# A change to a kernel

A Trainium2 kernel in raw Bass. Each change is traced through the code before it is run; then its result is given, and at the end why.

## The inputs

From the reference program:

~~~python
kernel_name = 'mk_gnn_preln_d2_gnn_r8_b52c8a'
~~~

The reference program's inputs, by name, type and shape:

~~~text
x: float32 [6250, 128]
src: int32 [106250]
dst: int32 [106250]
edge_attr_128: float32 [106250, 128]
edge_weight: float32 [106250]
L0_gnn_W_msg: float32 [384, 128]
L0_gnn_W_self: float32 [128, 128]
L1_gnn_W1_l: float32 [128, 128]
L1_gnn_b1_l: float32 [128]
L1_gnn_W1_r: float32 [128, 128]
L1_gnn_W2_l: float32 [128, 128]
L1_gnn_b2_l: float32 [128]
L1_gnn_W2_r: float32 [128, 128]
~~~

## The kernel

This version passes the check below. Parts that the changes do not touch are left out, as marked.

~~~python
from contextlib import ExitStack
import numpy as np
import concourse.bass as bass
from concourse import mybir
from concourse.alu_op_type import AluOpType as ALU
F32 = mybir.dt.float32
I32 = mybir.dt.int32
F32R = mybir.dt.float32r
BF16 = mybir.dt.bfloat16
U8 = mybir.dt.uint8
ACT = mybir.ActivationFunctionType
AX = mybir.AxisListType
N = 6250
E = 106250
D = 128
NB = 49
NP = NB * 128
NT = 831
EP = NT * 128
NV = 277
PADN = 6252
LEADW = 64
FAR = 30000
NWC = 13
NCAND = 18
NG = 70
EPS = 1e-5
ND = 3
NPR = 7
NCOV = 6
NU = 3
NK = 4
NDG = 2
NVS = 2
VB = 8
BG = 38
BM = 34
NPQ = 6
KW = BM // 4
NKW = 13 - KW
PARTS = ((0, 7), (7, NWC))
NMW = 32 * (NB - BM)
START0 = 0
G0 = 1
GE = 6
SUB = 8
LEAD = 1
GAPS = (5, 5, 6, 4, 4, 6)
EVERY = 3
SPACE = 3
WM = 2.2
MEND = 30
UC = 0.37
UF = 0.3
PACE = 12
NX = (5, 4)
AHEAD = 3
NDEN = 27
KPAD = 83424
START1 = 4
# ... lines 61 to 67 stand in the diff
    "gather_sum.dve": -8, "split.dve": 2, "gather_sum.pe": 1, "give.act": -1,
    "gather1.act": -2, "gather.dve": 1, "give_r.dve": -2, "gather_sum.act": -1, "gather1.pe": -1,
    "give.pe": 1,
}
QG = 7
NJ = 4
NR = 3
def spread(n):
    f = min(max(n / N, 0.0), 1.0)
    return 6.0 * (2 * 50000 * f * (1 - f)) ** 0.5 + 60
def node_span(e0, e1):
    lo = 0
    while lo < N and 17 * (lo + 1) + spread(lo + 1) <= e0:
        lo += 1
    hi = lo
    while hi < NP and 17 * hi - spread(hi) <= e1:
        hi += 1
    return lo, hi
def cover_blocks():
    out = []
    for g in range(NG):
        lo, hi = node_span(1536 * g, min(1536 * g + 1535, EP - 1))
        hi = min(hi, PADN + 4)
        out.append((lo // 128, min((hi + 127) // 128, NB)))
    out[-1] = (out[-1][0], NB)
    return out
def cand_start(w):
    return int(min(max((68 * w - 996) // 128, 0), NT - NCAND))
CI, CIO, CI32, CP, CP32, CDUM, CTHR, CN0, CT0, CLB, CUB, CC1, CC2 = np.cumsum(
    [0, 128, 128, 32, 1, 1, 1, NWC, 2 * NWC, NWC, 1, 1, NWC]).tolist()
NCON = CC2 + NWC
KA, KB, KF, KL, KG, KH, KC = np.cumsum([0, 832, 831, 3, 3, 1, 1]).tolist()
NIDX = 2 * NT + NV + NG
NCHK = KC + NWC * NCAND
def constants():
    p = np.arange(128)
    c = np.zeros((128, NCON), np.float32)
    c[:, CI:CI + 128] = np.eye(128)
    c[:, CIO:CIO + 128] = np.arange(128)
    c[:, CI32:CI32 + 32] = np.arange(32)
    c[:, CP] = p
    c[:, CP32] = p % 32
    c[:, CDUM] = NP + p
    cov = cover_blocks()
    c[:, CLB] = 0
    c[:, CUB] = NP
    for g, (a, b) in enumerate(cov):
        c[g, CLB] = 128 * a
        c[g, CUB] = 128 * b - 1
    for k in range(NWC):
        w = 128 * k + p
        t0 = np.array([cand_start(v) for v in w])
        c[:, CTHR + k] = 4 * w + 2
        c[:, CN0 + 2 * k] = 4 * w
        c[:, CN0 + 2 * k + 1] = 4 * w + 2
        c[:, CT0 + k] = t0
        c[:, CC1 + k] = np.where(t0 == 0, 0, 1)
        c[:, CC2 + k] = np.where(t0 == NT - NCAND, NCAND, NCAND - 1)
    return c
def layout(x, src, dst, ea, ew, wm, ws, w1l, b1, w1r, w2l, b2, w2r):
    pad = EP - E
    srcp = np.concatenate([src, np.zeros(pad, np.int32)])
    dstp = np.concatenate([dst, np.full(pad // 2, PADN, np.int32), np.full(pad - pad // 2, PADN + 2, np.int32)])
    ewp = np.concatenate([ew, np.zeros(pad, np.float32)])
    dstf = np.concatenate([dstp, np.full(256, FAR, np.int32)])
    srcf = np.concatenate([srcp, np.zeros(256, np.int32)])
    ewf = np.concatenate([ewp, np.zeros(256, np.float32)])
    srcl, dstl, ewl = [np.concatenate([np.full(LEADW, v, a.dtype), a]) for a, v in ((srcf, 0), (dstf, FAR), (ewf, 0))]
    def fold(a):
        return np.ascontiguousarray(a.reshape(NV, 128, 3).transpose(1, 0, 2).reshape(128, NT))
    p = np.arange(128)
    chk = np.zeros((128, NCHK), np.int32)
    chk[:, KA:KA + 832] = dstf[(NT * p)[:, None] + np.arange(832)[None]]
    chk[:, KB:KB + 831] = dstf[(NT * p)[:, None] + LEADW + np.arange(831)[None]]
    v = np.minimum(3 * p[:, None] + np.arange(3)[None], NV - 1)
    chk[:, KF:KF + 3] = dstp[384 * v]
    chk[:, KL:KL + 3] = dstp[384 * v + 383]
    g = np.minimum(p, NG - 1)
    chk[:, KG] = dstp[1536 * g]
    chk[:, KH] = dstp[np.minimum(1536 * g + 1535, EP - 1)]
# ... lines 148 to 157 left out
    return {
# ... lines 159 to 169 left out
        "bia": np.ascontiguousarray(np.broadcast_to(np.concatenate([b1, b2])[None], (128, 2 * D))),
    }
def build(nc, A, out):
# ... lines 173 to 175 left out
    def sem(name):
        return ctx.enter_context(nc.semaphore(name))
# ... lines 178 to 190 left out
    with ctx:
        ps = [ctx.enter_context(nc.psum_tensor(f"ps{i}", [128, 512], F32)) for i in range(4)]
        pc = ctx.enter_context(nc.psum_tensor("pc", [128, 4, 512], F32))
# ... lines 194 to 208 left out
        ident = con[:, CI:CI + 128]
# ... lines 210 to 220 left out
        OH = sb("OH", [128, 2, NCOV, 128], F32)
# ... lines 222 to 229 left out
        H = sb("H", [128, NB, D], F32)
# ... lines 231 to 306 left out
        s_go = {k: sem("s_go_" + k) for k in ("sp", "act", "dve", "pe", "pool")}
# ... lines 308 to 331 left out
        def common_dve(e):
# ... lines 333 to 338 left out
            link(e, e.tensor_tensor(cnd[:, :, :], cand, thr.unsqueeze(2).broadcast_to([128, NWC, NCAND]), ALU.is_lt))
# ... lines 340 to 357 left out
            def stats(c):
                i = c % 2
                e.wait_ge(s_xc[c], 16)
                for b in range(7):
                    last = e.bn_stats(st[:, i, b, :], H[:, 7 * c + b, :])
                link(e, last)
                for b in range(7):
                    last = e.bn_aggr(mv[:, i, b, :], st[:, i, b, :])
                link(e, last)
# ... lines 367 to 379 left out
            def positions(part):
                k0, k1 = PARTS[part]
                n = k1 - k0
                e.wait_ge(s_rf[part], 16 * n)
                link(e, e.tensor_tensor(rcm[:, k0:k1, :], rows[:, k0:k1, :],
                                        thr[:, k0:k1].unsqueeze(2).broadcast_to([128, n, 128]), ALU.is_lt))
                link(e, e.tensor_reduce(cnt[:, k0:k1], rcm[:, k0:k1, :], AX.X, ALU.add))
                link(e, e.scalar_tensor_tensor(c1f[:, k0:k1], c1f[:, k0:k1], 128.0, cnt[:, k0:k1], ALU.mult, ALU.add))
                if part == 0:
                    e.tensor_scalar(pos[:, k0:k1], c1f[:, k0:k1], 2.0, None, ALU.mult).then_inc(s_pos, 1)
                else:
                    e.tensor_scalar(pos[:, k0:KW], c1f[:, k0:KW], 2.0, None, ALU.mult)
# ... lines 392 to 402 left out
        def common_act(e):
# ... lines 404 to 406 left out
            def apply(c):
                e.wait_ge(s_rs, c + 1)
                for b in range(7):
                    last = e.activation(H[:, 7 * c + b, :], H[:, 7 * c + b, :], ACT.Relu,
                                        bias=nm[:, c % 2, b:b + 1], scale=rs[:, c % 2, b:b + 1])
                last.then_inc(s_ln, 1)
# ... lines 413 to 420 left out
        def common_pool(e):
            e.wait_ge(s_c1, 1)
            for part, (k0, k1) in enumerate(PARTS):
                for k in range(k0, k1):
# ... lines 425 to 443 left out
        def turns():
# ... lines 445 to 450 left out
            def edge_steps(table, acc, width, first):
# ... lines 452 to 458 left out
                steps = [("sp", turn), ("pool", gather)]
                if first:
                    steps += [
                        ("sp", lambda e, t: e.dma_start(swt[:, :], rows_of(A["eww"], t))),
                        ("sp", lambda e, t: e.dma_start(sR[:, 128:256], rows_of(A["ea"], t))),
# ... lines 464 to 467 left out
                steps += [
                    ("dve", lambda e, t: e.tensor_copy(sdf[:, :], sdt[:, 1:2])),
                    ("dve", lambda e, t: e.tensor_scalar(sdg[:, :], ident, sdf[:, 0:1], None, ALU.mult)),
# ... lines 471 to 485 left out
            def flip(o, t):
                return ("pe", lambda e, b: e.transpose(ps[2][:, 128 * o:128 * o + 128], t, ident))
# ... lines 488 to 490 left out
            load = lambda dst, t: ("sp", lambda e, b: e.dma_start(dst, rows_of(t, b)))
            store = lambda t, srct: ("sp", lambda e, b: e.dma_start(rows_of(t, b), srct))
# ... lines 493 to 530 left out
            last = sage(s2_d, g2_d, 6) + [
# ... lines 532 to 541 left out
            return [
# ... lines 543 to 545 left out
                loop(NB, *mix),
                loop(NT, *edge_steps(g1_d, s1_d, 128, False)),
                loop(NB, *sage(s1_d, g1_d, 4), dve(lambda e: e.tensor_scalar(sy[:, :], sy[:, :], 0.0, None, ALU.max)),
                     store(g2_d, sy[:, :])),
                loop(NT, *edge_steps(g2_d, s2_d, 128, False)),
                loop(NB - 1, *last, store(out, sy[:, :])),
                once(*[(en, lambda e, b, f=f: f(e, NB - 1)) for en, f in last],
                     ("sp", lambda e, b: e.dma_start(out[128 * (NB - 1):N, :], sy[0:rest, :]))),
            ]
        def general(me):
            def run(e):
                if me in ("sp", "pool"):
                    e.wait_ge(s_hst, 16 * 7)
                if me == "pool":
                    e.wait_ge(s_wf, 16 * NWC)
                if me == "pe":
                    e.wait_ge(s_lw, 32)
                if me == "dve":
                    e.wait_ge(s_wf, 16 * NWC)
                    e.wait_ge(s_ln, 7)
                    e.wait_ge(s_lw, 32)
                groups = turns()
                def body(g, n, steps, i):
                    for s, (who, f) in enumerate(steps):
                        if who == me:
                            if g + s:
                                e.wait_ge(s_go[me], 16)
                                e.sem_clear(s_go[me])
                            ins = f(e, i)
                            if who == "pool":
                                ins.then_inc(s_pd[g], 16)
                                own = sum(w == "pool" for w, _ in steps)
                                nth = sum(w == "pool" for w, _ in steps[:s + 1])
                                e.wait_ge(s_pd[g], i * (16 * own) + 16 * nth)
                                e.sem_inc(s_go[steps[(s + 1) % len(steps)][0]], 16)
                            elif s + 1 < len(steps):
                                ins.then_inc(s_go[steps[s + 1][0]], 16)
                            elif n == 1:
                                ins.then_inc(s_go[groups[g + 1][1][0][0] if g + 1 < len(groups) else "sp"], 16)
                            else:
                                ins.then_inc(s_go[steps[0][0]], 16)
                for g, (n, steps) in enumerate(groups):
                    if any(who == me for who, _ in steps):
                        if n == 1:
                            body(g, n, steps, 0)
                        else:
                            with e.Fori(0, n) as i:
                                body(g, n, steps, i)
                    if n > 1 and steps[0][0] == me and groups[g + 1][1][0][0] != me:
                        e.wait_ge(s_go[me], 16)
                        e.sem_clear(s_go[me])
                        e.sem_inc(s_go[groups[g + 1][1][0][0]], 16)
                if me == "sp":
                    e.wait_ge(s_go[me], 16)
            return run
        tasks = []
        nt = [0]
        def task(name, **parts):
            for who, part in parts.items():
                for i, f in enumerate(part if isinstance(part, list) else [part]):
                    tasks.append((nt[0] + lag.get(name + "." + who, 0) + i * lag.get(name, 0), who, f))
        def tick():
            nt[0] += 1
        lag = dict(LAG)
        cover = cover_blocks()
        first = [min(g for g in range(NG) if cover[g][0] <= b < cover[g][1]) for b in range(NB)]
        final = [max(g for g in range(NG) if cover[g][0] <= b < cover[g][1]) for b in range(NB)]
        assert max(final[b] - first[b] + 1 for b in range(NB)) <= NCOV
        NGP = final[BM - 1] + 1
        GQ0 = first[BM]
        NGQ = NG - GQ0
        thr = con[:, CTHR:CTHR + NWC]
        s_ga = [sem(f"s_ga{i}") for i in range(ND)]
        s_ea = [sem(f"s_ea{i}") for i in range(ND)]
        s_eq = [sem(f"s_eq{i}") for i in range(2)]
        s_xt = [sem(f"s_xt{i}") for i in range(3)]
        s_xs = [sem(f"s_xs{i}") for i in range(3)]
        s_cs = [sem(f"s_cs{i}") for i in range(2)]
        s_gs = [sem(f"s_gs{i}") for i in range(3)]
        s_rr = [sem(f"s_rr{i}") for i in range(2)]
        s_one, s_sw, s_p1, s_pe, s_oh, s_p2, s_ab, s_tr, s_tb, s_li0, s_rd, s_x1, s_q2, s_r2 = [
            sem(n) for n in ("s_one", "s_sw", "s_p1", "s_pe", "s_oh", "s_p2", "s_ab", "s_tr", "s_tb", "s_li0", "s_rd",
                             "s_x1", "s_q2", "s_r2")]
        s_iv, s_tab, s_tt, s_te, s_cn, s_cr, s_jr, s_cm, s_ce, s_sq1, s_q1, s_qe, s_mm = [
            sem(n) for n in ("s_iv", "s_tab", "s_tt", "s_te", "s_cn", "s_cr", "s_jr", "s_cm", "s_ce", "s_sq1", "s_q1",
                             "s_qe", "s_mm")]
        s_t1, s_t2, s_t4, s_t5, s_t6, s_t7 = [sem(f"s_t{i}") for i in (1, 2, 4, 5, 6, 7)]
        s_h, s_pt, s_pv, s_pr, s_pq = [sem(n) for n in ("s_h", "s_pt", "s_pv", "s_pr", "s_pq")]
        reader = {}
        def hand(bank, reads, value):
            before = reader.get(bank)
            reader[bank] = (reads, value)
            def wait(e):
                if before:
                    e.wait_ge(*before)
            return wait
        def group_tiles(g):
            return min(12, NT - 12 * g)
        def stored(e, ring, turns_):
            n = len(ring)
            for k in range(n):
                mine = [m for m in turns_ if m % n == k]
                if mine:
                    e.wait_ge(ring[k], 16 * (max(mine) // n + 1))
        def slots(e):
            e.wait_ge(s_li, 48)
            base = dix[:, NT:NT + NV]
            e.tensor_tensor(drel[:, :].rearrange("p (v j) -> p v j", j=3),
                            dix[:, 0:NT].rearrange("p (v j) -> p v j", j=3),
                            base.unsqueeze(2).broadcast_to([128, NV, 3]), ALU.subtract)
            e.tensor_scalar(rowid[:, :], dix[:, NT + NV:NT + NV + NG], con[:, CP32:CP32 + 1], None, ALU.add)
            link(e, e.tensor_copy(i128[:, :], iota))
            e.tensor_copy(ps[3][:, 0:64], i128[:, :].bitcast(F32))
            e.memset(Dq[:, :, :, 128:129], 1.0)
            link(e, e.memset(Dt[:, :, :, 256:257], 1.0))
            e.sem_inc(s_one, 1)
        def windows(e):
            e.wait_ge(s_wf, 16 * NWC)
            def field(c, out, f):
                f(out[:, 0:KW, :], winr[:, :, :, c], 0)
                link(e, f(out[:, KW:NWC, :], wewr[:, :, :, c], KW))
            def halves(t):
                return t.rearrange("p k (h s) -> p k h s", h=2)
            node0 = con[:, CN0:CN0 + 2 * NWC].rearrange("p (k h) -> p k h", h=2)
            field(1, wdl, lambda o, t, k: e.tensor_tensor(
                halves(o), halves(t),
                node0[:, k:k + o.shape[1], :].unsqueeze(3).broadcast_to([128, o.shape[1], 2, 64]), ALU.subtract))
            field(0, rows, lambda o, t, k: e.tensor_scalar(o, t, 7, None, ALU.arith_shift_right))
            link(e, e.scalar_tensor_tensor(wky[:, :, :], wdl[:, :, :], -1.0, wdl[:, :, :], ALU.add, ALU.mult))
            link(e, e.scalar_tensor_tensor(rcm[:, :, :], wky[:, :, :], 512.0, rows[:, :, :], ALU.mult, ALU.add))
            link(e, e.scalar_tensor_tensor(rcm[:, :, :], wdl[:, :, :], float(NB), rcm[:, :, :], ALU.mult, ALU.add))
            field(0, rows, lambda o, t, k: e.tensor_scalar(o, t, 127, None, ALU.bitwise_and))
            link(e, e.tensor_copy(wky[:, :, :], rows[:, :, :]))
            e.sem_inc(s_tab, 1)
        def node_counts(e):
            here = rows[:, :, 0:64].bitcast(F32)
            for j in range(4):
                h = 64 * (j // 2)
                link(e, e.tensor_scalar(here, wdl[:, :, h:h + 64], float(j % 2), None, ALU.is_equal))
                link(e, e.tensor_reduce(cnq[:, :, j], here, AX.X, ALU.add))
            e.sem_inc(s_cn, 1)
        def cnt_out(e):
            e.wait_ge(s_cn, 1)
            e.dma_start(cnt_d.rearrange("(k p j) o -> p k (j o)", p=128, j=4), cnq).then_inc(s_cr, 16)
            e.wait_ge(s_cr, 16)
            e.dma_start(cn49, cnt_d[0:NP, :].rearrange("(b p) o -> b (p o)", p=128)).then_inc(s_cr, 16)
        def flip_tables(i):
# ... lines 693 to 711 stand in the diff
            def pe(e):
                bank(e)
                for k in range(NKW):
                    a, z = max(32 * BM - 128 * (KW + k), 0), min(32 * NB - 128 * (KW + k), 128)
                    o = 128 * (KW + k) + a - 32 * BM
                    last = e.transpose(ps[2][:, o:o + z - a], wewr[a:z, k, :, 2].bitcast(F32), ident[a:z, a:z])
                last.then_inc(s_tt, 1)
            def dve(e):
                T = [128, NMW, 2]
                e.wait_ge(s_tt, 9)
                link(e, e.tensor_copy(wp[:, 0, :, :], ps[2][:, 0:NMW].unsqueeze(2).broadcast_to(T)))
                link(e, e.tensor_tensor(wre[:, :], ps[2][:, 0:NMW], wp[:, 0, :, 0], ALU.subtract))
                e.sem_inc(s_te, 1)
                link(e, e.tensor_copy(wp[:, 1, :, :], wre[:, :].unsqueeze(2).broadcast_to(T)))
                link(e, e.tensor_tensor(wre[:, :], wre[:, :], wp[:, 1, :, 0], ALU.subtract))
                link(e, e.tensor_copy(wp[:, 2, :, :], wre[:, :].unsqueeze(2).broadcast_to(T)))
            task("flip_weights", pe=pe, dve=dve)
        def flip_counts():
            bank = hand(2, s_iv, 1)
            def pe(e):
                e.wait_ge(s_cr, 32)
                bank(e)
                e.transpose(ps[2][:, 0:NB], cn49, ident[0:NB, 0:NB]).then_inc(s_tt, 1)
            def dve(e):
                e.wait_ge(s_tt, 10)
                link(e, e.tensor_scalar(invc[:, :], ps[2][:, 0:NB], 1.0, None, ALU.max))
                e.sem_inc(s_iv, 1)
                link(e, e.reciprocal(invc[:, :], invc[:, :]))
            task("flip_counts", pe=pe, dve=dve)
        def edge_rows(e, dst, s, g, sems):
            for v in range(group_tiles(g) // 3):
                e0 = 1536 * g + 384 * v
                e.dma_start(dst[:, s, 3 * v:3 * v + 3, :],
                            A["ea"][e0:e0 + 384, :].rearrange("(p j) f -> p j f", j=3)).then_inc(sems[s], 16)
        def slot_weights(e, S, s, g):
            n = group_tiles(g)
            T = [128, n, 32]
            link(e, e.tensor_tensor(S[:, s, 0:n, :], con[:, CI32:CI32 + 32].unsqueeze(1).broadcast_to(T),
                                    drel[:, 12 * g:12 * g + n].unsqueeze(2).broadcast_to(T), ALU.is_equal))
            return e.tensor_tensor(S[:, s, 0:n, :], S[:, s, 0:n, :],
                                   ew[:, 12 * g:12 * g + n].unsqueeze(2).broadcast_to(T), ALU.mult)
        def load_group(g):
            s = g % ND
            def sp(e):
                if g >= ND:
                    e.wait_ge(s_p1, g - ND + 1)
                edge_rows(e, Dt[:, :, :, 128:256], s, g, s_ea)
            def pool(e):
                if g == 0:
                    e.wait_ge(s_hst, 16 * 7)
                    e.wait_ge(s_li, 48)
                if g >= ND:
                    e.wait_ge(s_p1, g - ND + 1)
                for t in range(group_tiles(g)):
                    c = 12 * g + t
                    e.indirect_dma_start(Dt[:, s, t, 0:128], None, h_d, bass.IndirectOffsetOnAxis(idx[:, c:c + 1], 0))\
                        .then_inc(s_ga[s], 16)
            def dve(e):
                if g >= ND:
                    e.wait_ge(s_p1, g - ND + 1)
                slot_weights(e, Sw, s, g).then_inc(s_sw, 1)
            task("load_group", sp=sp, pool=pool, dve=dve)
        def level1(g):
            s = g % ND
            nw = group_tiles(g) // 3
            bank = hand(0, s_pe, g + 1)
            def pe(e):
                if g == 0:
                    e.wait_ge(s_one, 1)
                e.wait_ge(s_ga[s], 192 * (g // ND) + 16 * group_tiles(g))
                e.wait_ge(s_ea[s], 64 * (g // ND) + 16 * nw)
                e.wait_ge(s_sw, g + 1)
                bank(e)
                for j in range(3):
                    for i in range(nw):
                        t = 3 * i + j
                        last = e.matmul(ps[0][32 * i:32 * i + 32, 0:257], Sw[:, s, t, :], Dt[:, s, t, :],
                                        start=(j == 0), stop=(j == 2), skip_group_check=True)
                last.then_inc(s_p1, 1)
            def act(e):
                e.wait_ge(s_p1, g + 1)
                gone = [b for b in range(BM) if first[b] <= g - NPR]
                if gone:
                    assert all(final[b] < g for b in gone)
                    e.wait_ge(s_p2, seq[gone[-1]] + 1)
                e.activation(Pt[0:32 * nw, g % NPR, :], ps[0][0:32 * nw, 0:257], ACT.Copy).then_inc(s_pe, 1)
            task("level1", pe=pe, act=act)
        def load_q(x):
            s = x % 2
            def sp(e):
                if x >= 2:
                    e.wait_ge(s_q1, x - 1)
                edge_rows(e, Dq[:, :, :, 0:128], s, GQ0 + x, s_eq)
            def dve(e):
                if x >= 2:
                    e.wait_ge(s_q1, x - 1)
                slot_weights(e, Sq, s, GQ0 + x).then_inc(s_sq1, 1)
            task("load_q", sp=sp, dve=dve)
        def level1_q(x):
# ... lines 811 to 813 left out
            bank = hand(0, s_qe, x + 1)
            def pe(e):
                e.wait_ge(s_eq[s], 64 * (x // 2) + 16 * nw)
                e.wait_ge(s_sq1, x + 1)
                bank(e)
                for j in range(3):
                    for i in range(nw):
                        t = 3 * i + j
                        last = e.matmul(ps[0][32 * i:32 * i + 32, 0:129], Sq[:, s, t, :], Dq[:, s, t, :],
                                        start=(j == 0), stop=(j == 2), skip_group_check=True)
                last.then_inc(s_q1, 1)
            def act(e):
                e.wait_ge(s_q1, x + 1)
# ... lines 827 to 830 left out
                e.activation(Pq[0:32 * nw, x % NPQ, :], ps[0][0:32 * nw, 0:129], ACT.Copy).then_inc(s_qe, 1)
            task("level1_q", pe=pe, act=act)
        seq = {}
        def block_sum(b):
# ... lines 835 to 837 left out
            bank = hand(1, s_ab, n + 1)
# ... lines 839 to 841 left out
            def dve(e):
                if n >= 2:
                    e.wait_ge(s_p2, n - 1)
                for i, g in enumerate(gs):
                    r = rows_in(g)
                    last = e.tensor_scalar(OH[0:r, n % 2, i, :], iota[0:r, :], 128.0 * b, rowid[0:r, g:g + 1],
                                           ALU.add, ALU.is_equal)
                last.then_inc(s_oh, 1)
            def pe(e):
# ... lines 851 to 853 left out
                else:
                    e.wait_ge(s_qe, final[b] - GQ0 + 1)
                bank(e)
                for i, g in enumerate(gs):
                    r = rows_in(g)
                    rhs = Pt[0:r, g % NPR, :] if b < BM else Pq[0:r, (g - GQ0) % NPQ, :]
                    last = e.matmul(ps[1][:, 0:width], OH[0:r, n % 2, i, :], rhs, start=(i == 0),
                                    stop=(i == len(gs) - 1))
                last.then_inc(s_p2, 1)
            def act(e):
# ... lines 864 to 867 left out
                e.activation(AB[:, n % 2, off:257], ps[1][:, 0:width], ACT.Copy).then_inc(s_ab, 1)
            def sp(e):
# ... lines 870 to 872 left out
            task("block_sum", dve=dve, pe=pe, act=act, sp=sp)
        flipped = set()
        def block_flip(b):
            flipped.add(b)
            n = seq[b]
            bank = hand(1, s_tb, n + 1)
            if b >= BM:
                hand(2, s_tb, n + 1)
            def pe(e):
# ... lines 882 to 884 left out
                bank(e)
                for o, t in enumerate((AB[:, n % 2, 0:128], AB[:, n % 2, 128:256], H[:, b, :])):
                    if o or b < BM:
                        last = e.transpose(ps[1][:, 128 * o:128 * o + 128], t, ident)
                last.then_inc(s_tr, 1)
            def act(e):
                if n >= 2:
                    e.wait_ge(s_li0, n - 1)
                if b >= BM:
                    e.wait_ge(s_mm, 7 * (b - BM + 1))
                    e.activation(Tb[:, n % 2, 0:128].rearrange("p (w h d) -> p w h d", h=2, d=2), in_order(ps[2][:, 0:128]),
                                 ACT.Copy)
                    e.wait_ge(s_tr, n + 1)
                    e.activation(Tb[:, n % 2, 128:384], ps[1][:, 128:384], ACT.Copy).then_inc(s_tb, 1)
                else:
                    e.wait_ge(s_tr, n + 1)
                    e.activation(Tb[:, n % 2, :], ps[1][:, 0:384], ACT.Copy).then_inc(s_tb, 1)
            task("block_flip", pe=pe, act=act)
        def block_mix(b):
            n = seq[b]
            i = n % 2
            bank = hand(0, s_rd, n + 1)
            def pe(e):
# ... lines 908 to 910 left out
                bank(e)
# ... lines 912 to 936 left out
            def sp(e):
# ... lines 938 to 946 left out
            task("block_mix", pe=pe, dve=[product, add, moments, variance], sp=[sp], act=[act])
# ... lines 948 to 982 left out
        def give(L, b):
            m = len(turn_of)
            turn_of[L, b] = m
            bank = hand(1, s_pv, m + 1)
            def pe(e):
                e.wait_ge(s_h, m + 1)
                bank(e)
                e.transpose(ps[1][:, 384:512], ht[:, m % 3, :], ident).then_inc(s_pt, 1)
            def act(e):
# ... lines 992 to 996 left out
                e.activation(hT[:, m % 2, :], ps[1][:, 384:512], ACT.Copy).then_inc(s_pv, 1)
            task("give", pe=pe, act=act)
        def give_r(L, b):
            m = turn_of[L, b]
            o = (0, 2)[L]
            bank = hand(o, s_pq, m + 1)
            def pe(e):
                e.wait_ge(s_pv, m + 1)
                bank(e)
# ... lines 1006 to 1012 left out
            def sp(e):
                e.wait_ge(s_pq, m + 1)
                e.dma_start((r1_d, r2_d)[L][128 * b:128 * b + 128, :], rt[:, m % 2, :]).then_inc(s_rr[m % 2], 16)
            task("give_r", pe=pe, dve=dve, sp=sp)
# ... lines 1017 to 1027 left out
        def every(t, n):
            t = t.rearrange("p (c two) -> p c two", two=2)
            return t.unsqueeze(1).broadcast_to([128, n, t.shape[1], 2])
        def each(t, n):
            return t.unsqueeze(2).broadcast_to([128, t.shape[1], n, 2])
        def hot(i):
            k, mine = octs[i]
            def dve(e):
                if i == 0:
                    e.wait_ge(s_te, 8)
                R = Rt[:, i // 2 % NR, :, :]
                if i % 2 == 0:
                    if i >= 2 * NR:
                        e.wait_ge(s_cm, 2 * (i - 2 * NR + 2))
                    link(e, e.tensor_tensor(pairs(R), every(ip[:, 0:128], 16), each(remT[:, 8 * k:8 * k + 16, :], 64),
                                            ALU.is_equal))
                if i >= NJ:
                    e.wait_ge(s_cm, 2 * (i - NJ + 1))
# ... lines 1046 to 1048 left out
                if mine:
                    m = k - 4 * BM
                    link(e, found)
                    if m >= 2:
                        e.wait_ge(s_cm, 2 * (octs.index((k - 2, True)) + 1))
# ... lines 1054 to 1059 left out
                found.then_inc(s_jr, 1)
            task("hot", dve=dve)
        def count(t):
# ... lines 1063 to 1067 left out
            def pe(e):
                e.wait_ge(s_jr, i + 1)
                if t >= 2:
                    e.wait_ge(s_ce, t - 1)
                for j in range(4):
# ... lines 1073 to 1076 left out
                    for a, J in enumerate(products):
                        for h in range(2):
                            slot = slice(64 * h, 64 * h + 64)
                            to = pc[:, 2 * (t % 2) + h, 128 * j:128 * j + 128].rearrange("p (d q) -> p d q", d=2)
                            last = e.matmul(to[:, :, 0:NB], Rt[slot, i // 2 % NR, w + 8 * (i % 2), :],
                                            J[slot, :].rearrange("p (d q) -> p d q", d=2),
                                            start=(a == 0), stop=(a == len(products) - 1))
                last.then_inc(s_cm, 1)
            def act(e):
                if i % 4 == 0 and not mine and n >= 2:
                    e.wait_ge(s_cs[n % 2], 16 * (n // 2))
                e.wait_ge(s_cm, t + 1)
                if mine and b > BM:
                    e.wait_ge(s_mm, 7 * (b - BM))
                o = 16 * (k % 4) + 8 * v
                dst = (Mt if mine else Cb[:, n % 2, :, :]).rearrange("p q (h c) -> p h q c", h=2)[:, :, :, o:o + 8]
                src = pc[:, 2 * (t % 2):2 * (t % 2) + 2, :].rearrange("p h (c q) -> p h q c", c=8)[:, :, 0:NB, :]
                e.activation(dst, src, ACT.Copy).then_inc(s_ce, 1)
            def sp(e):
                e.wait_ge(s_ce, t + 1)
                e.dma_start(c_d[b], Cb[:, n % 2, :, :]).then_inc(s_cs[n % 2], 16)
            if i % 4 == 3 and v == 1 and not mine:
                task("count", pe=pe, act=act, sp=sp)
            else:
                task("count", pe=pe, act=act)
# ... lines 1102 to 1104 left out
        def weigh(b, j):
            bank = hand(2, s_iv, 1) if j == 0 else None
            def pe(e):
                if j == 0:
                    bank(e)
                    e.wait_ge(s_ce, 2 * (octs.index((4 * b + 3, True)) + 1))
                    if b == BM:
                        e.wait_ge(s_ln, 7)
                for q in range(7 * j, 7 * j + 7):
                    last = e.matmul(ps[2][:, 0:128], H[:, q, :], Mt[:, q, :], start=(q == 0), stop=(q == NB - 1))
                last.then_inc(s_mm, 1)
# ... lines 1116 to 1156 left out
        unit_nth = [unit_by[:t + 1].count(unit_by[t]) for t in range(4 * NI)]
        def unit_done(e, t):
            e.wait_ge(s_kv if unit_by[t] == "dve" else s_ka, unit_nth[t])
        def load_counts(i):
            qg = q_group(i)
            bs = chunk_of(i)
            def sp(e):
# ... lines 1164 to 1171 left out
            task("load_counts", sp=sp)
        def cast(t):
# ... lines 1174 to 1176 left out
            def go(e):
                if t < NK:
                    e.wait_ge(s_mm, 7 * (NB - BM))
                    e.wait_ge(s_q1, NGQ)
# ... lines 1181 to 1185 left out
                src = Ut[:, i % NU, 0:n, q0:q1, :].rearrange("p b q d -> p q b d")
                if unit_by[t] == "dve":
                    e.tensor_copy(dst, src).then_inc(s_kv, 1)
                else:
                    e.activation(dst, src, ACT.Copy).then_inc(s_ka, 1)
            task("cast", **{unit_by[t]: go})
        def split_load(L, x):
            n = 7 * L + x
            j = QO[L][x]
            def sp(e):
                if n == 0:
                    all_counts(e)
                    e.wait_ge(s_q1, NGQ)
# ... lines 1199 to 1203 left out
            task("split_load", sp=sp)
        def split(L, x):
# ... lines 1206 to 1208 left out
            def free(e):
                e.wait_ge(s_s7[n % 2], 16 * (n // 2 + 1))
                if L == 0:
                    e.wait_ge(s_tr, max(seq[b] for b in range(7 * j, 7 * j + 7)) + 1)
                    e.wait_ge(s_mm, 7 * (NB - BM))
                else:
                    e.wait_ge(s_dm, 2 * (unit_at[NCK - 1, QO[0].index(j)] + 1))
            def act(e):
                free(e)
                e.activation(hi[:, sl, :], sp7[:, n % 2, :, :], ACT.Copy).then_inc(s_hl, 1)
# ... lines 1219 to 1224 left out
        def dense(t):
# ... lines 1226 to 1231 left out
            def pe(e):
# ... lines 1233 to 1235 left out
                if x == 0 and t % 2 == 0:
                    if k == 0:
                        e.wait_ge(s_ce, len(parts))
                    if k >= AHEAD:
                        e.wait_ge(s_ge, k - AHEAD + 1)
                for j in range(q0, q1):
                    q = QG * qg + j
                    for part in (hi, lo):
                        last = e.matmul(pc[:, k % AHEAD, 0:n], part[:, q, :], Kt[:, t % NK, j - q0, 0:n],
                                        start=(x == 0 and t % 2 == 0 and j == 0 and part is hi),
                                        stop=(x == 6 and j == 6 and part is lo))
                last.then_inc(s_dm, 1)
            task("dense", pe=pe)
        ll_of_chunk = {}
        def take(k):
            n = 128 * len(chunks[k % NCK])
            def dve(e):
# ... lines 1253 to 1255 left out
                for o in range(0, n, 128):
                    last = e.tensor_copy(aT[:, k % 2, o:o + 128].rearrange("p (w h d) -> p w h d", h=2, d=2),
                                         in_order(pc[:, k % AHEAD, o:o + 128]))
                last.then_inc(s_ge, 1)
            task("take", dve=dve)
        def gather(L, x):
# ... lines 1262 to 1278 left out
            def dve(e):
# ... lines 1280 to 1284 left out
                e.tensor_tensor(Sg[:, s, 0:n, :], con[:, CI32:CI32 + 32].unsqueeze(1).broadcast_to(T),
                                drel[:, 12 * g:12 * g + n].unsqueeze(2).broadcast_to(T), ALU.is_equal)\
# ... lines 1287 to 1294 left out
        def gather1(L, x):
# ... lines 1296 to 1299 left out
            bank = hand(0, s_ge1, z + 1)
            def pe(e):
                e.wait_ge(s_gg[s], gcount[z])
                e.wait_ge(s_sg, z + 1)
                bank(e)
                for j in range(3):
                    for i in range(nw):
                        last = e.matmul(ps[0][32 * i:32 * i + 32, 0:D], Sg[:, s, 3 * i + j, :], Dg[:, s, 3 * i + j, :],
                                        start=(j == 0), stop=(j == 2), skip_group_check=True)
                last.then_inc(s_g1, 1)
            def act(e):
# ... lines 1311 to 1318 left out
                e.activation(Pg[0:32 * nw, x % NPR, :], ps[0][0:32 * nw, 0:D], ACT.Copy).then_inc(s_ge1, 1)
            task("gather1", pe=pe, act=act)
        gll = {}
        def gather_sum(L, b):
# ... lines 1323 to 1327 left out
            def dve(e):
# ... lines 1329 to 1331 left out
                for i, g in enumerate(gs):
                    n = rows_in(g)
                    last = e.tensor_scalar(OH[0:n, y % 2, i, :], iota[0:n, :], 128.0 * b, rowid[0:n, g:g + 1],
                                           ALU.add, ALU.is_equal)
                last.then_inc(s_go2, 1)
            bank = hand(1, s_gv, y + 1)
            def pe(e):
                e.wait_ge(s_go2, y + 1)
                e.wait_ge(s_ge1, L * NGG + groups.index(final[b]) + 1)
                bank(e)
                for i, g in enumerate(gs):
                    n = rows_in(g)
                    last = e.matmul(ps[1][:, 0:D], Pg[0:n, groups.index(g) % NPR, :], OH[0:n, y % 2, i, :],
                                    start=(i == 0), stop=(i == len(gs) - 1))
                last.then_inc(s_g2, 1)
            def act(e):
# ... lines 1348 to 1350 left out
                e.activation(gT[:, y % 2, :], ps[1][:, 0:D], ACT.Copy).then_inc(s_gv, 1)
# ... lines 1352 to 1356 left out
        def load_terms(L, bs, kind):
# ... lines 1358 to 1364 left out
            def sp(e):
# ... lines 1366 to 1368 left out
                if n < 2 and L == 0:
                    e.wait_ge(s_p2, NB)
                    e.wait_ge(s_mm, 7 * (NB - BM))
# ... lines 1372 to 1375 left out
            task("load_terms", sp=sp)
        nll = [0]
        vplan = []
        def apply_w(L, b):
# ... lines 1380 to 1396 left out
            def pe(e):
# ... lines 1398 to 1401 left out
                if m == 0:
                    e.wait_ge(s_ce, len(parts))
# ... lines 1404 to 1452 left out
        def finish(v):
# ... lines 1454 to 1462 left out
            def dve(e):
                e.wait_ge(s_lg, v + 1)
                e.wait_ge(s_v2, m1)
                for m in range(m0, m1):
                    last = e.tensor_scalar(vs[:, v % NVS, m - m0, :], vs[:, v % NVS, m - m0, :], lns[:, m:m + 1], None,
                                           ALU.subtract)
                last.then_inc(s_o, 1)
            def sp(e):
# ... lines 1471 to 1477 left out
            task("finish", dve=dve, sp=sp)
# ... lines 1479 to 1526 left out
        for g in range(ND):
            load_group(g)
        for i in range(8):
            flip_tables(i)
        flip_weights()
        task("node_counts", dve=node_counts, sp=cnt_out)
# ... lines 1533 to 1571 left out
        for g in range(NGP):
            for u in range(SUB):
                if u == 0:
                    level1(g)
                    if g + ND < NGP:
                        load_group(g + ND)
# ... lines 1578 to 1582 left out
                while done[1] < k:
# ... lines 1584 to 1590 left out
                    count(done[1])
# ... lines 1592 to 1698 left out
        def direct(me):
            def run(e):
# ... lines 1701 to 1703 left out
                if me == "sp":
# ... lines 1705 to 1707 left out
        with nc.Block() as block:
            @block.sync
            def _(e):
                common_sp(e)
                choose(e, general("sp"), direct("sp"))
# ... lines 1713 to 1728 left out
NAMES = ["x", "src", "dst", "edge_attr_128", "edge_weight", "L0_gnn_W_msg", "L0_gnn_W_self", "L1_gnn_W1_l",
# ... lines 1730 to 1741 left out
~~~

## The check

Each version is built for the chip and then run in the instruction-level simulator with its race detector on. The run must end, and the outputs must be finite and agree with the reference within bounds. A version can fail by a data race, a semaphore race, a deadlock, NaN or inf, wrong values, a read of memory that it has not written, or a refusal by the build. The simulator fills memory that was never written with NaN and refuses most reads of bytes that still belong to an earlier tile.

## Change 1, to the kernel above

~~~diff
--- before.py
+++ after.py
@@ -61,7 +61,7 @@
 LAG = {
     "block_sum.dve": -6, "hot.dve": -2, "block_norm.dve": -3, "count.act": 1,
     "give.act": -1, "block_mix.act": 3, "load_q.dve": 3, "block_mix.dve": 1,
-    "count.pe": 1, "load_group.sp": 5, "load_group.dve": 1, "flip_weights.dve": 1, "node_counts.dve": 1,
+    "count.pe": 1, "load_group.sp": 5, "load_group.dve": 1, "flip_weights.dve": 2, "node_counts.dve": 1,
     "node_counts.sp": 5,
 }
 LAG2 = {
@@ -693,19 +693,20 @@
             src, dst = ((rcm, keyT), (wky, remT))[i % 2]
             k0 = 4 * (i // 2)
             n = min(4, NWC - k0)
-            bank = hand(2, s_te, i + 1)
+            o = (2, 0)[i % 2]
+            bank = hand(o, s_te, i + 1)
             def pe(e):
                 if i == 0:
                     e.wait_ge(s_tab, 1)
                 bank(e)
                 for k in range(n):
-                    last = e.transpose(ps[2][:, 128 * k:128 * k + 128], src[:, k0 + k, :], ident)
+                    last = e.transpose(ps[o][:, 128 * k:128 * k + 128], src[:, k0 + k, :], ident)
                 last.then_inc(s_tt, 1)
             def act(e):
                 e.wait_ge(s_tt, i + 1)
                 c = min(128 * n, 32 * NB - 128 * k0)
                 e.activation(dst[:, 128 * k0:128 * k0 + c, :],
-                             ps[2][:, 0:c].unsqueeze(2).broadcast_to([128, c, 2]), ACT.Copy).then_inc(s_te, 1)
+                             ps[o][:, 0:c].unsqueeze(2).broadcast_to([128, c, 2]), ACT.Copy).then_inc(s_te, 1)
             task("flip_tables", pe=pe, act=act)
         def flip_weights():
             bank = hand(2, s_te, 9)
~~~

### Trace

1. Hunks in order.
 - LAG: `"flip_weights.dve"` goes from 1 to 2, which moves the DVE part of `flip_weights` one tick later in its queue.
 - `flip_tables`: the bank is now `o = (2, 0)[i % 2]`, so even i uses ps[2] and odd i uses ps[0], with `hand(o, s_te, i + 1)`.
 - The transposes write `ps[o]`.
 - The activation reads `ps[o]`. Semaphores touched are s_tt and s_te; destinations keyT and remT are unchanged.

2. Waits returned by `hand`, by hand. i=0, bank 2: none. i=1, bank 0: none, because only `load_group` is created before it in the printed lines and it calls no `hand`. i=2: s_te>=1. i=3: s_te>=2. i=4: 3. i=5: 4. i=6: 5. i=7: 6. `flip_weights` does `hand(2, s_te, 9)` and gets (s_te, 7); before the change it got (s_te, 8). `flip_counts` gets (s_te, 9). `level1(0)` now gets (s_te, 8) for bank 0, where it had none.

3. Is each bank free when PE rewrites it? ACT increments s_te in its own order, once per i. At i=2 PE needs the i=0 read finished, and s_te>=1 says that. At i=7 it needs the i=5 read, and s_te>=6 says that. For `flip_weights`, the last reader of ps[2] is i=6, whose completion is value 7. ACT may be reading ps[0] for i=7 at that time, which is another bank, so no PSUM collision arises.

4. Shapes. For i=0 to 5, n=4 and 512 fp32 columns fill one 2 KiB bank of `[128, 512]`. For i=6 and 7, k0=12, n=1, c=min(128, 1568-1536)=32. ps[0] has the same shape as ps[2], so both transpose and read fit. ACT may read PSUM and PE may write it.

5. PE at i=1 no longer waits for s_te>=1. It reads wky, covered by `e.wait_ge(s_tab, 1)` at i=0 on the same queue, after `windows` has written wky and rcm. ACT's `e.wait_ge(s_tt, i + 1)` still names the i-th transpose group, since PE matmuls complete in program order.

6. Who increments s_te? ACT does eight times, and the `flip_weights` DVE part once through `e.sem_inc(s_te, 1)`. Formerly the DVE increment followed s_tt>=9, which followed PE's s_te>=8, so it came after all eight. Now that chain proves only seven. Could value 8 be made of seven ACT increments and the DVE one? By this chain alone, yes. The waits at risk are `if i == 0: e.wait_ge(s_te, 8)` in `hot(0)` and the new bank wait of `level1(0)`. A false pass there would let PE overwrite ps[0] under the i=7 read.

7. Is there another edge from ACT i=7 to the DVE increment? `hot(0)` runs on DVE and itself waits for s_te>=8. If it stands ahead of `flip_weights` in the DVE queue, only ACT can supply 8 at that wait, and the DVE increment follows it. Then PE's s_te>=8 is also safe, since value 8 always includes i=7 and the DVE increment is the ninth.

8. Queue position. `task` keys a part by `nt[0] + lag`. `flip_weights.dve` gets its tick plus 2, `hot.dve` its tick minus 2. So `hot(0)` precedes when it is created fewer than four ticks later. The `while done[1] < k` loop suggests that counts begin early in the groups. The 212 octs with two counts each must fit roughly 50 groups of SUB=8 steps, which also points to an early start. The lines that fix this (1533 to 1571 and 1578 to 1590) and the sort are left out. The larger lag only strengthens this position.

9. Does the order in step 7 deadlock? `hot(0)` needs ACT i=7, which needs PE transposes 0 to 7, which need s_tab and s_te values up to 6. None needs DVE's `flip_weights`. PE `flip_weights` needs 7, also from ACT. No cycle appears. `wp` is built later by one tick; its readers are DVE parts of "mine" octs (k >= 4*BM).

10. `flip_counts` waits for 9, which both producers must have reached, and `level1(0)` is created after the flips, so its PE part follows them.

11. Weighing. The riskiest new access is the `level1(0)` matmul into ps[0] after ACT i=7 reads it, guarded by s_te>=8. It is closed by `hot(0)`'s `e.wait_ge(s_te, 8)` ahead of the DVE increment, as the lags indicate. If that order did not hold, a semaphore race on s_te would come first. The forecast leans to a pass, with that doubt kept.

Verdict before the run: it passes the check (chance of passing: 62 in 100).

### Result

The version failed with a semaphore race.

~~~text
SemaphoreRace: DVE (I-21945) increments semaphore 172:s_te from 8 to 9 and is not ordered after PE (I-5528)'s wait for it >= 8, which can be met by Activation (I-1937) (incremented it to 8) and also by this update: on hardware the wait may pass after either.
~~~

## Trying a fix

Step 6 found it: I-1937 is ACT's eighth increment, the update from 8 to 9 is `e.sem_inc(s_te, 1)` in `flip_weights`, and I-5528 is likely the bank wait of `level1(0)`. A DVE wait for `s_te` >= 8 ahead of that increment supplies the lost order.

~~~diff
--- before.py
+++ after.py
@@ -721,4 +721,5 @@
                 T = [128, NMW, 2]
                 e.wait_ge(s_tt, 9)
+                e.wait_ge(s_te, 8)
                 link(e, e.tensor_copy(wp[:, 0, :, :], ps[2][:, 0:NMW].unsqueeze(2).broadcast_to(T)))
                 link(e, e.tensor_tensor(wre[:, :], ps[2][:, 0:NMW], wp[:, 0, :, 0], ALU.subtract))
~~~

Before the DVE increment only ACT can bring `s_te` to 8, so the new wait orders the ninth increment after all eight, for `level1(0)` and `hot(0)` alike. ACT's eighth needs only transposes already queued on PE ahead of `flip_weights`, so no cycle appears. The split banks and PE's wait for 7 stay. What remains is a fault in left-out users of ps[0] that this message hid; that weighs little. Chance of passing: 90 in 100.

The patched version passed the check.

The patched version was not run on a chip. The patch cures the fault and keeps both banks. It holds more than the increment: the two reads of `ps[2]` in `flip_weights` now also wait for ACT's i = 7 read, an overlap given up. That the PE wait is the one of `level1(0)` was given as likely; the left-out lines were not checked.

## Why change 1 failed

An increment that a wait for at least a count did not count is safe when it is ordered after that wait, or after the increments that the wait counted. It races when it is ordered after neither and the wait can also be met by it in place of a counted one. The pass bears this out: a DVE wait for ACT's eight increments was enough, with no edge added from PE's wait to DVE.

Before the change both orders were there. The PE part of `flip_weights` waited for 8 ahead of the transposes whose `s_tt` the DVE part awaits. With the banks split that wait became one for 7, and the wait for 8 moved to `level1(0)`, later on PE.

The wait in `hot(0)` would have given the second order had it stood ahead of the increment on DVE. The message therefore says that it did not.

On a chip, if DVE increments before ACT finishes i = 7, PE could overwrite ps[0] during that read. The Trainium skill's page on PSUM calls such an overlap a collision.

The trace in hindsight. Step 6 reached the hazard: seven ACT increments plus the DVE one can make 8, with `level1(0)` as a waiter. Step 7 named the right condition for safety: a DVE wait for 8 ahead of the DVE increment.

Step 8 is where the trace went wrong. It took the queue position of `hot(0)` from tick estimates, while the lines that fix it were left out, and step 11 rested the pass on that position. The failed run shows that the order was absent, and the patched version passes once `flip_weights` carries such a wait itself.

A wait in another task on the same engine guards an increment only through its place in the queue. With that place unproven, the open answer of step 6 should have weighed more than the estimate. The recount of bank waits in step 2 and the seven in step 6 hold.

To carry over. When a change lowers or moves a wait on a semaphore that has two producing engines, as here by splitting one bank's hand-over chain into two, list every wait on that semaphore. For each increment that the wait does not count, find an edge that puts it after the wait or after the increments counted, and do not take that edge from an estimated queue position.
